# A change to a kernel

A Trainium2 kernel in raw Bass. Each change is traced through the code before it is run; then its result is given, and at the end why.

## The inputs

From the reference program:

~~~python
kernel_name = 'mk_macaron_d1_jaxref_r8_b7d470'
_drawn_inputs = setup_inputs
def setup_inputs(seed: int=0):
    np.random.seed(seed)
    _w = jnp.asarray
    def _L0_attn_setup():
        import jax, jax.numpy as jnp
        import numpy as np
        B, T, C = (4, 512, 128)
        H = 16
        D = C // H
        W_SCALE = 0.02
        key = jax.random.key(seed)
        ks = jax.random.split(key, 9)
        inp = {'x': jax.random.normal(ks[0], (B, T, C), dtype=jnp.float32)}
        for i, nm in enumerate(['q', 'k', 'v', 'o']):
            inp[f'W{nm}'] = jax.random.normal(ks[1 + i], (C, C), dtype=jnp.float32) * W_SCALE
            inp[f'b{nm}'] = jnp.zeros((C,), dtype=jnp.float32)
        return inp
    _L0_attn_in = _L0_attn_setup()
    def _L0_ffn_setup():
        import jax, jax.numpy as jnp
        import numpy as np
        E = 8
        K = 2
        CAP_FACTOR = 1.0
        key = jax.random.key(seed)
        k0, k1, k2, k3 = jax.random.split(key, 4)
        B, S, M, H = (4, 256, 128, 512)
        x = jax.random.normal(k0, (B, S, M), jnp.float32)
        wg = jax.random.normal(k1, (M, E), jnp.float32) * 0.02
        w1 = jax.random.normal(k2, (E, M, H), jnp.float32) * 0.02
        b1 = jnp.zeros((E, H), jnp.float32)
        w2 = jax.random.normal(k3, (E, H, M), jnp.float32) * 0.02
        b2 = jnp.zeros((E, M), jnp.float32)
        return {'x': x, 'wg': wg, 'w1': w1, 'b1': b1, 'w2': w2, 'b2': b2}
    _L0_ffn_in = _L0_ffn_setup()
    _d = {'L0_attn_x': _L0_attn_in['x'], 'L0_attn_Wq': _L0_attn_in['Wq'], 'L0_attn_bq': _L0_attn_in['bq'], 'L0_attn_Wk': _L0_attn_in['Wk'], 'L0_attn_bk': _L0_attn_in['bk'], 'L0_attn_Wv': _L0_attn_in['Wv'], 'L0_attn_bv': _L0_attn_in['bv'], 'L0_attn_Wo': _L0_attn_in['Wo'], 'L0_attn_bo': _L0_attn_in['bo'], 'L0_ffn_wg': _L0_ffn_in['wg'], 'L0_ffn_w1': _L0_ffn_in['w1'], 'L0_ffn_b1': _L0_ffn_in['b1'], 'L0_ffn_w2': _L0_ffn_in['w2'], 'L0_ffn_b2': _L0_ffn_in['b2']}
    _x0 = _d['L0_attn_x']
    _d['L0_attn_x'] = jax.random.normal(jax.random.fold_in(jax.random.key(seed), 1), (8, 512, 128), dtype=_x0.dtype)
    del _x0
    return _d
def setup_inputs(seed=0):
    import zlib
    import numpy as np
    out = dict(_drawn_inputs(seed))
    spreads = {'L0_attn_bq': (0.0, 2.0),
     'L0_attn_bk': (0.0, 2.0),
     'L0_attn_bv': (0.0, 0.369),
     'L0_attn_bo': (0.0, 0.1),
     'L0_ffn_b1': (0.0, 0.381),
     'L0_ffn_b2': (0.0, 0.1)}
    factors = {'L0_attn_Wq': 37.826, 'L0_attn_Wk': 23.844, 'L0_attn_Wv': 8.0}
    for name, (base, spread) in spreads.items():
        noise = np.random.default_rng([zlib.crc32(name.encode()), seed]).standard_normal(out[name].shape)
        drawn = base * np.exp(spread * noise) if base else spread * noise
        out[name] = jnp.asarray(drawn.astype(out[name].dtype))
    for name, factor in factors.items():
        out[name] = (out[name] * factor).astype(out[name].dtype)
    return out
~~~

## The kernel

This version passes the check below. Parts that the changes do not touch are left out, as marked.

~~~python
import concourse.bass as bass
from concourse import mybir
from contextlib import ExitStack
F32 = mybir.dt.float32
F32R = mybir.dt.float32r
BF16 = mybir.dt.bfloat16
I32 = mybir.dt.int32
ALU = mybir.AluOpType
ACT = mybir.ActivationFunctionType
AX = mybir.AxisListType.X
P = 128
NB, SEQ, C = 8, 512, 128
N = NB * SEQ
NT = N // P
GT = SEQ // P
NG = NT // GT
E, K, H = 8, 2, 512
HC = H // P
LD = 12
EARLY = (NG // 2, NG - 2)
XB = 4
RB = 4
CAP = K * N // E
NCH = CAP // P
NSB = E * CAP // 512
HEADS, HD = 16, 8
EPS = 1e-5
FAR = -3e38
RSQRT_SEED = 1597463007.0
NEG_EIGHTH_SEED = RSQRT_SEED - 3 * 2.0 ** 23 - 2.0 ** 31
class Chain:
    def __init__(self, eng, sem):
        self.eng, self.sem, self.n, self.turns = eng, sem, 0, 0
    def add(self, ins):
        ins.then_inc(self.sem, 1)
        self.n += 1
    def wait(self, n=None):
        self.eng.wait_ge(self.sem, self.turns + (self.n if n is None else n))
    def then(self, ins):
        self.add(ins)
        self.wait()
    def enter(self, i, count):
        self.start, self.count, self.turns = self.n, count, i * count
    def leave(self, turns):
        assert self.n - self.start == self.count, (self.n - self.start, self.count)
        self.n, self.turns = self.start + turns * self.count, 0
def macaron(nc, x_in, Wq, bq, Wk, bk, Wv, bv, Wo, bo, wg, w1, b1, w2, b2, out):
    ctx = ExitStack()
    with ctx:
        def sb(name, shape, dt=F32):
            return ctx.enter_context(nc.sbuf_tensor(name, shape, dt))
        def scoped(stage, name, shape, dt=F32):
            return stage.enter_context(nc.sbuf_tensor(name, shape, dt))
        def sem(name):
            return ctx.enter_context(nc.semaphore(name))
        def sems(name, n):
            return [sem(f"{name}{i}") for i in range(n)]
        xf = x_in.rearrange("b s c -> (b s) c")
        of = out.rearrange("b s c -> (b s) c")
        xn_dram = nc.dram_tensor("xn_dram", (N, C), F32, kind="Internal").ap()
        y_dram = nc.dram_tensor("y_dram", (E * CAP, C), F32, kind="Internal").ap()
        def rows(dram, at, tiles=GT):
            return dram[bass.ds(at, tiles * P), :].rearrange("(t p) c -> p t c", p=P)
# ... lines 64 to 78 left out
        WT = sb("WT", [P, 4, C])
# ... lines 80 to 95 left out
        gate = sb("gate", [P, K, NT])
        slot = sb("slot", [P, K, NT], I32)
        gidx = sb("gidx", [P, E * NCH], I32)
        bank = [ctx.enter_context(nc.psum_tensor(f"bank{i}", [P, 512], F32)) for i in range(8)]
# ... lines 100 to 132 left out
        inverse_done = sem("inverse_done")
        gathered = sems("gathered", 4)
        w_loaded = sems("w_loaded", 2)
        xT_ready = sem("xT_ready")
        xh_ready = sem("xh_ready")
        xl_ready = sem("xl_ready")
        h_ready = sems("h_ready", HC)
        hf_ready = sems("hf_ready", HC)
# ... lines 141 to 150 left out
        def row_scalars(ch, dve, t0, t1, others=iter(())):
            ts = slice(t0, t1)
            st, v, half, y, a = stats[:, ts], *(nw[:, q, ts] for q in range(4))
            def then(ins):
                ch.add(ins)
                done = ch.n
                next(others, None)
                ch.wait(done)
            ch.wait()
# ... lines 160 to 162 left out
            ch.add(dve.tensor_tensor(a, a, a, ALU.mult))
            then(dve.tensor_scalar(mean[:, ts], half, 0.5, None, ALU.mult))
            then(dve.scalar_tensor_tensor(a, a, C / 4, y, ALU.mult, ALU.add))
            then(dve.tensor_scalar(a, a, 1.0 / C, None, ALU.mult))
            ch.add(dve.tensor_scalar(v, a, EPS, None, ALU.add))
            then(dve.tensor_scalar(half, a, -0.5, -0.5 * EPS, ALU.mult, ALU.add))
            then(dve.tensor_scalar(y.bitcast(I32), v.bitcast(I32), -0.5, RSQRT_SEED, ALU.mult, ALU.add))
# ... lines 170 to 174 left out
        def row_statistics(ch, dve, groups):
            for g in groups:
                dve.wait_ge(x_arrived[g % 4], 16 * (g // 4 + 1))
                for t in range(GT * g, GT * g + GT):
                    ch.add(dve.bn_stats(stats[:, t], x_sb[:, t]))
                    yield
        NBIAS = E * HC + E + 1
        def turn_bank(g):
            return bank[0] if g % 2 == 0 else bank[1]
        def transpose_weights(pe):
            pe.wait_ge(small_in[0], 64)
            for j in range(4):
                nc.tensor.transpose(bank[4][:, j * P:(j + 1) * P], wraw[:, j], ident[:])
            pe.wait_ge(small_in[1], 16 * 6)
            nc.tensor.transpose(bank[5][:, 0:NBIAS], brows[:], ident[0:NBIAS, 0:NBIAS]).then_inc(WT_ps, 1)
        PARTS = (0, 3, 6, NG)
        def logit_bank(g):
            return bank[2] if g < PARTS[1] else bank[6] if g < PARTS[2] else bank[7]
        def bias_pairs(dve, ch):
            dve.wait_ge(small_in[1], 16 * 6)
            ch.then(dve.tensor_copy(bhi[:], brow[:]))
            ch.add(dve.tensor_tensor(blo[:], brow[:], bhi[:].bitcast(F32), ALU.subtract))
            ch.then(dve.tensor_scalar(bsum[:], bhi[:].bitcast(F32), part01[:, 0:1], None, ALU.mult))
            ch.then(dve.scalar_tensor_tensor(bpair[:], blo[:].bitcast(F32), part01[:, 1:2], bsum[:], ALU.mult, ALU.add))
        class Route:
            def __init__(self, f, stage):
# ... lines 201 to 211 left out
                self.cum = new("cum", [P, E, K * NT])
                self.base = new("base", [P, K * NT])
                self.at = new("at", [P, K * NT])
                self.at_i = new("at_i", [P, K * NT], I32)
                self.valid = new("valid", [P, K * NT])
                self.slotf = new("slotf", [P, K * NT])
                self.lof = new("lof", [P, K * NT])
                self.hif = new("hif", [P, K * NT])
                self.hi_oh = new("hi_oh", [P, K * NT, NCH])
# ... lines 221 to 228 left out
            def sync(self, sp):
                f = self.f
                for g in range(NG):
                    sp.wait_ge(norm_dve, NG * f + g + 1)
                    sp.wait_ge(norm_act, NG * f + g + 1)
                    sp.dma_start(rows(xn_dram, g * SEQ), self.xns[:, g % XB]).then_inc(xn_stored[g % XB], 16)
                    if f == 0 and g >= RB:
                        sp.wait_ge(exp_lo, g - RB + 1)
                        load_expert(sp, g)
# ... lines 238 to 248 left out
            def buffer_free(self, eng, g):
                G = NG * self.f + g
                if g >= XB:
                    eng.wait_ge(xn_stored[g % XB], 16 * (G // XB))
                    eng.wait_ge(turned, G - XB + 1)
            def scalar_norm(self, act, between=lambda g: None):
                f = self.f
                def norm(g):
                    act.wait_ge(rstd_done, 2 * f + (1 if g < EARLY[f] else 2))
                    self.buffer_free(act, g)
                    t = GT * g + GT - 1
                    nc.scalar.activation(self.xns[:, g % XB, GT - 1], x_sb[:, t], ACT.Identity,
                                         bias=nmr[:, t:t + 1], scale=rstd[:, t:t + 1]).then_inc(norm_act, 1)
                def xnT_out(g):
                    act.wait_ge(turned, NG * f + g + 1)
                    if g >= 2:
                        act.wait_ge(logits_done, NG * f + g - 1)
                    nc.scalar.copy(self.xnT[:, g % 2], turn_bank(g)[:]).then_inc(xnT_ready, 1)
                def logT_out(g):
                    act.wait_ge(logits_done, NG * f + g + 1)
                    if g >= 2:
                        act.wait_ge(logits_turned, NG * f + g - 1)
                    nc.scalar.copy(self.logT[:, g % 2], bank[3 + g % 2][0:E]).then_inc(logT_ready, 1)
# ... lines 272 to 281 left out
            def scalar_gate(self, act):
                act.wait_ge(gap_done, self.f + 1)
                nc.scalar.activation(self.e2[:], self.gap[:], ACT.Exp).then_inc(exp_gap, 1)
            def tensor(self, pe):
                f = self.f
                def turn(g):
                    pe.wait_ge(norm_dve, NG * f + g + 1)
                    pe.wait_ge(norm_act, NG * f + g + 1)
                    if g >= 2:
                        pe.wait_ge(xnT_ready, NG * f + g - 1)
                    for t in range(GT):
                        last = nc.tensor.transpose(turn_bank(g)[:, t * P:(t + 1) * P], self.xns[:, g % XB, t], ident[:])
                    last.then_inc(turned, 1)
                def logits(g):
                    pe.wait_ge(xnT_ready, NG * f + g + 1)
                    if g >= 2:
                        pe.wait_ge(logT_ready, NG * f + g - 1)
                    nc.tensor.matmul(bank[3 + g % 2][0:E], wg_sb[:], self.xnT[:, g % 2], start=True, stop=True).then_inc(logits_done, 1)
                def logits_back(g):
                    pe.wait_ge(logT_ready, NG * f + g + 1)
                    for t in range(GT * g, GT * g + GT):
                        last = nc.tensor.transpose(logit_bank(g)[:, t * E:(t + 1) * E], self.logT[:, g % 2, (t % GT) * P:(t % GT + 1) * P], ident[0:E, 0:E])
                    last.then_inc(logits_turned, 1)
                turn(0)
                for g in range(NG):
                    if g + 1 < NG:
                        turn(g + 1)
                    logits(g)
                    if g >= 1:
                        logits_back(g - 1)
                logits_back(NG - 1)
                if f == 0:
                    transpose_weights(pe)
                if f == 0:
                    pe.wait_ge(WT_sb, 2)
                pe.wait_ge(gap_done, f + 1)
                flat = self.choice[:].rearrange("p e k t -> p (e k t)")
                nc.tensor.matmul(bank[3][:], tri[:], flat, start=True, stop=True)
                nc.tensor.matmul(bank[4][:], ones_bf[:], flat, start=True, stop=True).then_inc(counts_done, 1)
                for q in range(4):
                    Q = 4 * f + q
                    pe.wait_ge(hi_ready, Q + 1)
                    for j in range(16):
                        if j < LD and j % 4 == 0:
                            pe.wait_ge(lo_ready, LD // 4 * Q + j // 4 + 1)
                        elif j == LD:
                            pe.wait_ge(lo_act, Q + 1)
                        last = nc.tensor.matmul(bank[5][0:E * NCH, 0:P], self.hi_tok[:, 16 * q + j], self.lo[:, q % 2, j],
                                                start=(q == 0 and j == 0), stop=(q == 3 and j == 15))
                    last.then_inc(lo_used, 1)
                pe.wait_ge(tokens_copied, f + 1)
                nc.tensor.transpose(bank[0][:, 0:E * NCH], self.tok[:], ident[0:E * NCH, 0:E * NCH]).then_inc(inverse_done, 1)
            def gpsimd_columns(self, gp):
                f = self.f
                gp.wait_ge(hi_known, f + 1)
                for k in range(K):
                    mine = self.hi_oh[:, k * NT:(k + 1) * NT]
                    nc.gpsimd.tensor_tensor(mine, mine, token_id[:].unsqueeze(2).to_broadcast([P, NT, NCH]), ALU.mult).then_inc(hi_step, 1)
                gp.wait_ge(hi_step, K * (f + 1))
                by_pair = self.choice[:].rearrange("p e k t -> p (k t) e")
                for q in range(4):
                    js = slice(16 * q, 16 * q + 16)
                    nc.gpsimd.tensor_tensor(self.hi_tok[:, js].rearrange("p j (e h) -> p j e h", e=E),
                                            by_pair[:, js].unsqueeze(3).to_broadcast([P, 16, E, NCH]),
                                            self.hi_oh[:, js].unsqueeze(2).to_broadcast([P, 16, E, NCH]), ALU.mult).then_inc(hi_ready, 1)
            def scalar_rows(self, act, ch):
                f = self.f
                act.wait_ge(slots_known, f + 1)
                for q in range(4):
                    Q = 4 * f + q
                    for j in range(16 - LD):
                        at = 16 * q + LD + j
                        ch.add(nc.scalar.activation(self.away[:, q % 2, j], iota_lo[:], ACT.Abs, bias=self.nlof[:, at:at + 1]))
                    ch.wait()
                    if Q >= 2:
                        act.wait_ge(lo_used, Q - 1)
                    nc.scalar.activation(self.lo[:, q % 2, LD:], self.away[:, q % 2], ACT.Relu, bias=1.0, scale=-1.0).then_inc(lo_act, 1)
            def top2(self, dve, ch, part):
                ts = slice(GT * PARTS[part], GT * PARTS[part + 1])
                n = ts.stop - ts.start
                L, w, top = self.L[:, ts], self.w[:, ts], self.top[:, ts]
                bt = lambda a: a.unsqueeze(2).to_broadcast([P, n, E])
                oh = [self.choice[:, :, k, ts].rearrange("p e t -> p t e") for k in range(K)]
                ch.then(dve.tensor_copy(L, logit_bank(PARTS[part])[:, ts.start * E:ts.stop * E].rearrange("p (t e) -> p t e", e=E)))
                for k in range(K):
                    mk = (self.m if k == 0 else self.m2)[:, ts]
                    ch.then(dve.tensor_reduce(mk, L, AX, ALU.max))
                    ch.then(dve.tensor_tensor(w, L, bt(mk), ALU.is_equal))
                    ch.then(dve.tensor_tensor(w, w, prefer[:].unsqueeze(1).to_broadcast([P, n, E]), ALU.mult))
                    ch.then(dve.tensor_reduce(top, w, AX, ALU.max))
                    ch.then(dve.tensor_tensor(oh[k], w, bt(top), ALU.is_equal))
                    if k == 0:
                        ch.then(dve.scalar_tensor_tensor(L, oh[0], FAR, L, ALU.mult, ALU.add))
            def vector(self, dve, ch):
                f = self.f
                for g in range(NG):
                    if g == 3:
                        row_scalars(ch, dve, GT * EARLY[f], NT)
                    self.buffer_free(dve, g)
                    for t in range(GT * g, GT * g + GT - 1):
                        last = dve.tensor_scalar(self.xns[:, g % XB, t % GT], x_sb[:, t], mean[:, t:t + 1], rstd[:, t:t + 1], ALU.subtract, ALU.mult)
                    last.then_inc(norm_dve, 1)
                if f == 0:
                    dve.wait_ge(consts, 1)
                    bias_pairs(dve, ch)
                for part in range(len(PARTS) - 1):
                    dve.wait_ge(logits_turned, NG * f + PARTS[part + 1])
                    self.top2(dve, ch, part)
                m, m2, gap, e2, choice = self.m, self.m2, self.gap, self.e2, self.choice
                dve.tensor_tensor(gap[:], m2[:], m[:], ALU.subtract).then_inc(gap_done, 1)
                ek = lambda a: a.unsqueeze(2).to_broadcast([P, E, K * NT])
                ch2 = choice[:].rearrange("p e k t -> p e (k t)")
                by_tok = lambda a: a.rearrange("p e j -> p j e")
                ch.add(dve.memset(self.cum[:, 0, 0:1], 0.0))
                ch.then(dve.tensor_tensor(self.pos[:], ch2, ek(expert_base[:]), ALU.mult))
                ch.then(dve.tensor_reduce(self.base[:], by_tok(self.pos[:]), AX, ALU.add))
                dve.wait_ge(counts_done, f + 1)
                fl = lambda a: a.rearrange("p e j -> p (e j)")
                ch.then(dve.tensor_tensor_scan(fl(self.cum[:])[:, 1:], bank[4][:, 0:E * K * NT - 1], fl(carry[:])[:, 1:], 0.0, ALU.add, ALU.mult))
                ch.then(dve.scalar_tensor_tensor(fl(self.cum[:]), bank[3][:], -1.0, fl(self.cum[:]), ALU.add, ALU.add))
                ch.then(dve.tensor_tensor(self.pos[:], self.cum[:], ch2, ALU.mult))
                ch.then(dve.tensor_reduce(self.at[:], by_tok(self.pos[:]), AX, ALU.add))
                ch.add(dve.tensor_copy(self.at_i[:], self.at[:]))
                ch.then(dve.tensor_scalar(self.valid[:], self.at[:], float(CAP), None, ALU.is_lt))
                ch.add(dve.tensor_scalar(self.at_i[:], self.at_i[:], P - 1, None, ALU.bitwise_and))
                ch.then(dve.tensor_tensor(self.slotf[:], self.at[:], self.valid[:], ALU.mult))
                ch.add(dve.tensor_copy(self.lof[:], self.at_i[:]))
                ch.then(dve.tensor_tensor(slot[:].rearrange("p k t -> p (k t)"), self.slotf[:], self.base[:], ALU.add))
                ch.then(dve.tensor_tensor(self.hif[:], self.at[:], self.lof[:], ALU.subtract))
                dve.tensor_scalar(self.nlof[:], self.lof[:], -1.0, None, ALU.mult).then_inc(slots_known, 1)
                dve.tensor_tensor(self.hi_oh[:], self.hif[:].unsqueeze(2).to_broadcast([P, K * NT, NCH]),
                                  iota_hi[:].unsqueeze(1).to_broadcast([P, K * NT, NCH]), ALU.is_equal).then_inc(hi_known, 1)
                for q in range(4):
                    Q = 4 * f + q
                    if Q >= 2:
                        dve.wait_ge(lo_used, Q - 1)
                    for j in range(LD):
                        last = dve.tensor_scalar(self.lo[:, q % 2, j], iota_lo[:], self.lof[:, 16 * q + j:16 * q + j + 1], None, ALU.is_equal)
                        if j % 4 == 3:
                            last.then_inc(lo_ready, 1)
                dve.wait_ge(exp_gap, f + 1)
                gf = lambda k: gate[:, k]
                ch.then(dve.tensor_scalar(self.top[:], e2[:], 1.0, None, ALU.add))
                ch.then(dve.reciprocal(gap[:], self.top[:]))
                vk = lambda k: self.valid[:, k * NT:(k + 1) * NT]
                ch.add(dve.scalar_tensor_tensor(gf(0), gap[:], 0.5, vk(0), ALU.mult, ALU.mult))
                ch.then(dve.tensor_tensor(e2[:], e2[:], gap[:], ALU.mult))
                ch.then(dve.scalar_tensor_tensor(gf(1), e2[:], 0.5, vk(1), ALU.mult, ALU.mult))
                dve.wait_ge(lo_used, 4 * (f + 1))
                dve.tensor_copy(self.tok[:], bank[5][0:E * NCH, 0:P]).then_inc(tokens_copied, 1)
                dve.wait_ge(inverse_done, f + 1)
                ch.then(dve.tensor_copy(gidx[:], bank[0][:, 0:E * NCH]))
        class Experts:
            def __init__(self, f, stage):
                self.f, self.b = f, NSB * f
                new = lambda name, shape, dt=F32: scoped(stage, f"{name}_{f}", shape, dt)
                self.xg = new("xg", [P, 4, GT, C])
                self.xh = new("xh", [P, 2, 512], F32R)
                self.xl = new("xl", [P, 2, 512], F32R)
                self.hf = new("hf", [P, HC, 512])
                self.hh = new("hh", [P, 2, HC, 512], F32R)
                self.hl = new("hl", [P, 2, HC, 512], F32R)
                self.yT = new("yT", [P, 512])
                self.y_sb = new("y_sb", [P, 2, GT, C])
            def schedule(self, eng, step):
                step(0, 0)
                step(0, 1)
                if self.f == 0:
                    for r in range(2, 6):
                        step(0, r)
                with eng.Fori(1 if self.f == 0 else 0, 3) as i:
                    for r in range(2, 6):
                        step(i, r)
                for r in range(2, 6):
                    step(3, r)
            @staticmethod
            def has(i, r, d):
                if isinstance(i, int):
                    return 0 <= 4 * i + r - d < NSB
                return True
            def sync(self, sp):
                def step(i, r):
                    s = 4 * i + r
                    if self.has(i, r, 2):
                        sp.wait_ge(y_ready, self.b + s - 1)
                        sp.dma_start(rows(y_dram, (s - 2) * 512), self.y_sb[:, r % 2]).then_inc(y_stored[r % 2], 16)
                    if r % 2 == 0 and not (isinstance(i, int) and (s < 2 or s + 2 >= NSB)):
                        slot_ = (r // 2 + 1) % 2
                        sp.wait_ge(hl_free, self.b + s)
                        sp.dma_start(wst[slot_][:].bitcast(F32), wres[:, bass.ds(2 * i + r // 2 + 1, 1)].rearrange("p a w n -> p (a w) n").bitcast(F32)).then_inc(w_loaded[slot_], 16)
                        sp.wait_ge(yT_ready, self.b + s)
                        sp.dma_start(bst[slot_][:], bcol[:, bass.ds((2 * i + r // 2 + 1) * (HC + 1), HC + 1)]).then_inc(w_loaded[slot_], 16)
                self.schedule(sp, step)
                for u in range(2):
                    sp.wait_ge(y_stored[u], 16 * NSB // 2 * (self.f + 1))
            def gpsimd(self, gp):
                for s in range(NSB):
                    S = self.b + s
                    if S >= 4:
                        gp.wait_ge(xT_ready, S - 3)
                    for t in range(GT):
                        j = GT * s + t
                        gp.indirect_dma_start(out=self.xg[:, s % 4, t], out_offset=None, in_=xn_dram,
                                              in_offset=bass.IndirectOffsetOnAxis(ap=gidx[:, j:j + 1], axis=0)).then_inc(gathered[s % 4], 16)
            def tensor(self, pe):
                f, b = self.f, self.b
                def turn(i, r):
                    pe.wait_ge(gathered[r % 4], 64 * (4 * f + i + r // 4 + 1))
                    pe.wait_ge(xl_ready, b + 4 * i + r)
                    for t in range(GT):
                        last = nc.tensor.transpose(bank[0][:, t * P:(t + 1) * P], self.xg[:, r % 4, t], ident[:])
                    last.then_inc(xT_ready, 1)
                def up(i, r, c):
                    w = wst[(r // 2) % 2]
                    s = 4 * i + r
                    if c == 0:
                        pe.wait_ge(xl_ready, b + s + 1)
                        pe.wait_ge(w_loaded[(r // 2) % 2], 32 * (4 * f + i + r // 4 + 1))
                    pe.wait_ge(hf_ready[c], b + s)
                    at = slice(c * P, (c + 1) * P)
                    nc.tensor.matmul(bank[1 + c][:], w[:, 0, at], self.xh[:, r % 2], start=True, stop=False)
                    nc.tensor.matmul(bank[1 + c][:], w[:, 0, at], self.xl[:, r % 2], start=False, stop=False)
                    nc.tensor.matmul(bank[1 + c][:], w[:, 2, at], self.xh[:, r % 2], start=False, stop=True).then_inc(h_ready[c], 1)
                def down(i, r, c):
                    w = wst[(r // 2) % 2]
                    s = 4 * i + r
                    pe.wait_ge(hl_ready[c], b + s + 1)
                    sums = bank[5 + 2 * (r % 2)]
                    if c == 0 and not (isinstance(i, int) and b + s < 2):
                        pe.wait_ge(yT_ready, b + s - 1)
                    at = slice(c * P, (c + 1) * P)
                    nc.tensor.matmul(sums[:], w[:, 1, at], self.hh[:, r % 2, c], start=(c == 0), stop=False)
                    nc.tensor.matmul(sums[:], w[:, 1, at], self.hl[:, r % 2, c], start=False, stop=False)
                    last = nc.tensor.matmul(sums[:], w[:, 3, at], self.hh[:, r % 2, c], start=False, stop=(c == HC - 1))
                    if c == HC - 1:
                        last.then_inc(hl_free, 1)
                def back(i, r):
                    s = 4 * i + r
                    pe.wait_ge(yT_ready, b + s + 1)
                    pe.wait_ge(y_ready, b + s)
                    for t in range(GT):
                        last = nc.tensor.transpose(bank[6][:, t * P:(t + 1) * P], self.yT[:, t * P:(t + 1) * P], ident[:])
                    last.then_inc(ytr_ready, 1)
                def step(i, r):
                    for c in range(HC):
                        if self.has(i, r, 0):
                            up(i, r, c)
                        if c == 1 and self.has(i, r, 2):
                            back(i, r - 2)
                        if self.has(i, r, 1):
                            down(i, r - 1, c)
                        if c == 0 and self.has(i, r, -1):
                            turn(i, r + 1)
                turn(0, 0)
                self.schedule(pe, step)
            def scalar(self, act):
                f, b = self.f, self.b
                def high(i, r):
                    act.wait_ge(xT_ready, b + 4 * i + r + 1)
                    nc.scalar.copy(self.xh[:, r % 2], bank[0][:]).then_inc(xh_ready, 1)
                def step(i, r):
                    s = 4 * i + r
                    if self.has(i, r, 2):
                        act.wait_ge(hl_free, b + s - 1)
                        act.wait_ge(ytr_ready, b + s - 2)
                        nc.scalar.activation(self.yT[:], bank[5 + 2 * (r % 2)][:], ACT.Identity,
                                             bias=bst[(r // 2 + 1) % 2][:, HC:HC + 1]).then_inc(yT_ready, 1)
                    for c in range(HC):
                        if self.has(i, r, 0):
                            act.wait_ge(h_ready[c], b + s + 1)
                            act.wait_ge(hl_ready[c], b + s)
                            bias = bst[(r // 2) % 2][:, c:c + 1]
                            one = nc.scalar.activation(self.hf[:, c], bank[1 + c][:], ACT.Relu, bias=bias)
                            if c == HC - 1:
                                one = nc.scalar.activation(self.hh[:, r % 2, c], bank[1 + c][:], ACT.Relu, bias=bias)
                            one.then_inc(hf_ready[c], 1)
                        if c == 0 and self.has(i, r, -1):
                            high(i, r + 1)
                high(0, 0)
                self.schedule(act, step)
            def vector(self, dve):
                f, b = self.f, self.b
                def low(i, r):
                    dve.wait_ge(xh_ready, b + 4 * i + r + 1)
                    dve.tensor_tensor(self.xl[:, r % 2], bank[0][:], self.xh[:, r % 2].bitcast(F32), ALU.subtract).then_inc(xl_ready, 1)
                def step(i, r):
                    s = 4 * i + r
                    here = self.has(i, r, 0)
                    def h_high(c):
                        dve.wait_ge(hf_ready[c], b + s + 1)
                        dve.tensor_copy(self.hh[:, r % 2, c], self.hf[:, c]).then_inc(hh_ready[c], 1)
                    def h_low(c):
                        if c < HC - 1:
                            dve.wait_ge(hh_ready[c], b + s + 1)
                        else:
                            dve.wait_ge(hf_ready[c], b + s + 1)
                        dve.tensor_tensor(self.hl[:, r % 2, c], self.hf[:, c], self.hh[:, r % 2, c].bitcast(F32), ALU.subtract).then_inc(hl_ready[c], 1)
# ... lines 579 to 589 left out
                    if here:
                        h_high(1)
                        h_high(2) if False else None
                        h_low(1)
                        h_high(2)
# ... lines 595 to 623 left out
        class Gather:
            def __init__(self, stage, f):
                self.f = f
                self.yg = scoped(stage, f"yg_{f}", [P, 2, K, GT, C])
            def gpsimd(self, gp):
                f = self.f
                for n in range(NG):
                    u = n % 2
                    for k in range(K):
                        if f * NG + n >= 2:
                            gp.wait_ge(yg_used[k], NG * f + n - 1)
                        for t in range(GT):
                            gp.indirect_dma_start(out=self.yg[:, u, k, t], out_offset=None, in_=y_dram,
                                                  in_offset=bass.IndirectOffsetOnAxis(ap=slot[:, k, GT * n + t:GT * n + t + 1], axis=0)).then_inc(yg_in[2 * u + k], 16)
        class Attention:
            STEPS = NG + 3
# ... lines 640 to 660 left out
                def turn_out(n):
                    pe.wait_ge(att_ready, n + 1)
                    if n >= 1:
                        pe.wait_ge(attT_ready, n)
                    for t in range(GT):
                        last = nc.tensor.transpose(bank[6][:, t * P:(t + 1) * P], self.att[:, n % 2, t], ident[:])
                    last.then_inc(att_turned, 1)
                def turn(n):
                    pe.wait_ge(an_ready, n + 1)
                    if n >= 1:
                        pe.wait_ge(anT_ready, n)
                    for t in range(GT):
                        last = nc.tensor.transpose(bank[0][:, t * P:(t + 1) * P], self.an[:, n % 2, t], ident[:])
                    last.then_inc(an_turned, 1)
                def project(n):
                    pe.wait_ge(attT_ready, n + 1)
                    if n >= 1:
                        pe.wait_ge(x_summed, n)
                    for t in range(GT):
                        at = slice(t * P, (t + 1) * P)
                        nc.tensor.matmul(bank[7][:, at], self.attT[:, n % 2, at], WT[:, 3], start=True, stop=False)
                        last = nc.tensor.matmul(bank[7][:, at], ones2[:], bpair[:, 2], start=False, stop=True)
                    last.then_inc(o_ready, 1)
                def keysum(n):
                    pe.wait_ge(k_rows, n + 1)
                    pe.wait_ge(v_copied, n + 1)
                    if n == 0:
                        pe.wait_ge(ones_col, 1)
                    else:
                        pe.wait_ge(att_ready, n)
                    for t in range(GT):
                        last = nc.tensor.matmul(bank[4][:, 0:C + 1], self.kk[:, n % 2, t], self.vv[:, n % 2, t], start=(t == 0), stop=(t == GT - 1))
                    last.then_inc(keysum_ready, 1)
                def q(n):
                    pe.wait_ge(anT_ready, n + 1)
                    if n >= 1:
                        pe.wait_ge(q_parts, n)
                    nc.tensor.matmul(bank[1][:], WT[:, 0], self.anT[:, n % 2], start=True, stop=True).then_inc(q_ready, 1)
                def query(n):
                    pe.wait_ge(kv_masked, 2 * n + 2)
                    pe.wait_ge(qT_ready, n + 1)
                    if n >= 1:
                        pe.wait_ge(att_ready, n)
                    for t in range(GT):
                        at = slice(t * P, (t + 1) * P)
                        nc.tensor.matmul(bank[5][:, at], self.qT[:, n % 2, at], self.kv[:, n % 2, 0:C], start=True, stop=True)
                        last = nc.tensor.matmul(bank[4][:, 256 + t * HEADS:256 + (t + 1) * HEADS], self.qT[:, n % 2, at],
                                                self.kv[:, n % 2, C:C + HEADS], start=True, stop=True)
                    last.then_inc(num_ready, 1)
                def kv(n):
                    if n >= 1:
                        pe.wait_ge(k_parts, n)
                        pe.wait_ge(v_copied, n)
                    for w in (0, 1):
                        for t in range(GT):
                            at = slice(t * P, (t + 1) * P)
                            nc.tensor.matmul(bank[2 + w][:, at], self.anT[:, n % 2, at], WT[:, 1 + w], start=True, stop=False)
                            last = nc.tensor.matmul(bank[2 + w][:, at], ones2[:], bpair[:, w], start=False, stop=True)
                        last.then_inc(kv_ready, 1)
# ... lines 720 to 736 left out
                def attT_out(n):
                    act.wait_ge(att_turned, n + 1)
                    if n >= 2:
                        act.wait_ge(o_ready, n - 1)
                    nc.scalar.copy(self.attT[:, n % 2], bank[6][:]).then_inc(attT_ready, 1)
                def norm(n):
                    act.wait_ge(an_scale, n + 1)
                    if n >= 2:
                        act.wait_ge(an_turned, n - 1)
                    for t in range(GT):
                        last = nc.scalar.activation(self.an[:, n % 2, t], x_sb[:, GT * n + t], ACT.Identity,
                                                    bias=self.rsa[:, n % 2, 1, t:t + 1], scale=self.rsa[:, n % 2, 0, t:t + 1])
                    last.then_inc(an_ready, 1)
                def anT_out(n):
                    act.wait_ge(an_turned, n + 1)
                    if n >= 2:
                        act.wait_ge(kv_ready, 2 * (n - 1))
                    nc.scalar.copy(self.anT[:, n % 2], bank[0][:]).then_inc(anT_ready, 1)
                def q_act(n):
                    u = n % 2
                    act.wait_ge(q_ready, n + 1)
                    if n >= 2:
                        act.wait_ge(qT_ready, n - 1)
                    nc.scalar.activation(self.qe[:, u], bank[1][:], ACT.Relu, bias=nbq[:], scale=-1.0).then_inc(q_split, 1)
                    nc.scalar.activation(self.qr[:, u], bank[1][:], ACT.Relu, bias=bcol[:, NBIAS - 1:NBIAS])
                    act.wait_ge(q_split, n + 1)
                    nc.scalar.activation(self.qe[:, u], self.qe[:, u], ACT.Exp, scale=-1.0).then_inc(q_parts, 1)
                def k_act(n):
                    u = n % 2
                    act.wait_ge(kv_ready, 2 * n + 1)
                    if n >= 2:
                        act.wait_ge(k_rows, n - 1)
                    nc.scalar.activation(self.ke[:, u], bank[2][:], ACT.Relu, scale=-1.0).then_inc(k_split, 1)
                    nc.scalar.activation(self.kr[:, u], bank[2][:], ACT.Relu)
                    act.wait_ge(k_split, n + 1)
                    nc.scalar.activation(self.ke[:, u], self.ke[:, u], ACT.Exp, scale=-1.0).then_inc(k_parts, 1)
                def v_out(n):
                    act.wait_ge(kv_ready, 2 * n + 2)
                    if n >= 2:
                        act.wait_ge(keysum_ready, n - 1)
                    nc.scalar.copy(self.vv[:, n % 2, :, 0:C], bank[3][:].rearrange("p (t c) -> p t c", c=C)).then_inc(v_copied, 1)
# ... lines 778 to 787 left out
            def vector(self, dve, ch):
                def add_rows(n, k, t):
                    if t == 0:
                        dve.wait_ge(yg_in[2 * (n % 2) + k], 64 * (n // 2 + 1))
                        if k == 1:
                            dve.wait_ge(yg_used[0], n + 1)
                    at = GT * n + t
                    one = dve.scalar_tensor_tensor(x_sb[:, at], self.yg[:, n % 2, k, t], gate[:, k, at:at + 1], x_sb[:, at], ALU.mult, ALU.add)
                    if t == GT - 1:
                        one.then_inc(yg_used[k], 1)
                def an_statistics(n):
                    dve.wait_ge(yg_used[1], n + 1)
                    if n >= 2:
                        dve.wait_ge(an_ready, n - 1)
                    for t in range(GT):
                        last = dve.bn_stats(self.sta[:, n % 2, t], x_sb[:, GT * n + t])
                    last.then_inc(an_stats, 1)
                def scale_steps(n):
# ... lines 806 to 812 left out
                    ch.wait(done)
                    ch.add(dve.tensor_scalar(v, self.agg[:, u, :, 1], EPS, None, ALU.add))
                    done = ch.n
                    yield
# ... lines 817 to 837 left out
                def k_sum(n):
                    dve.wait_ge(k_parts, n + 1)
                    if n >= 2:
                        dve.wait_ge(keysum_ready, n - 1)
                    dve.tensor_tensor(self.kk[:, n % 2].rearrange("p t c -> p (t c)"), self.ke[:, n % 2], self.kr[:, n % 2], ALU.add).then_inc(k_rows, 1)
                def q_sum(n):
                    dve.wait_ge(q_parts, n + 1)
                    if n >= 2:
                        dve.wait_ge(num_ready, n - 1)
                    dve.tensor_tensor(self.qT[:, n % 2], self.qe[:, n % 2], self.qr[:, n % 2], ALU.add).then_inc(qT_ready, 1)
                def kv_mask(n):
                    u = n % 2
                    dve.wait_ge(keysum_ready, n + 1)
                    if n >= 2:
                        dve.wait_ge(num_ready, n - 1)
                    dve.tensor_tensor(self.kv[:, u, 0:C], bank[4][:, 0:C], block_mask[:], ALU.mult).then_inc(kv_masked, 1)
                    dve.tensor_tensor(self.kv[:, u, C:C + HEADS], head_mask[:], bank[4][:, C:C + 1].to_broadcast([P, HEADS]), ALU.mult).then_inc(kv_masked, 1)
                def den_max(n):
                    dve.wait_ge(num_ready, n + 1)
                    dve.tensor_scalar(self.den[:, n % 2], bank[4][:, 256:256 + GT * HEADS].rearrange("p (t h) -> p t h", h=HEADS), 1e-6, None, ALU.max).then_inc(den_step, 1)
                def den_inverse(n):
                    dve.wait_ge(den_step, 2 * n + 1)
                    dve.reciprocal(self.den[:, n % 2], self.den[:, n % 2]).then_inc(den_step, 1)
                def divide(n):
                    u = n % 2
                    dve.wait_ge(den_step, 2 * n + 2)
                    if n >= 2:
                        dve.wait_ge(att_turned, n - 1)
                    dve.tensor_tensor(self.att[:, u].rearrange("p t (h d) -> p (t h) d", d=HD), bank[5][:].rearrange("p (a d) -> p a d", d=HD),
                                      self.den[:, u].rearrange("p t h -> p (t h)").unsqueeze(2).to_broadcast([P, GT * HEADS, HD]), ALU.mult).then_inc(att_ready, 1)
                def residual(n):
                    dve.wait_ge(o_ready, n + 1)
                    xb = x_sb[:, GT * n:GT * n + GT]
                    dve.tensor_tensor(xb, bank[7][:].rearrange("p (t c) -> p t c", c=C), xb, ALU.add).then_inc(x_summed, 1)
                def statistics(n):
                    dve.wait_ge(x_summed, n + 1)
                    for t in range(GT * n, GT * n + GT):
                        ch.add(dve.bn_stats(stats[:, t], x_sb[:, t]))
# ... lines 876 to 878 left out
                for s in range(self.STEPS):
# ... lines 880 to 884 left out
                    scale = scale_steps(s) if front else iter(())
                    next(scale, None)
                    if s == 0:
                        for _ in scale:
                            pass
                    for k in range(K):
                        for t in range(GT):
                            if s + 1 < NG:
                                add_rows(s + 1, k, t)
                            next(scale, None)
                        if k == 0 and middle:
                            kv_mask(s - 2)
                    for _ in scale:
# ... lines 898 to 910 left out
                statistics(NG - 1)
        chain = [None]
        def dve_chain(dve):
            if chain[0] is None:
                chain[0] = Chain(dve, dve_step)
            chain[0].eng = dve
            return chain[0]
        act_steps = [None]
        def act_chain(act):
            if act_steps[0] is None:
                act_steps[0] = Chain(act, act_step)
            act_steps[0].eng = act
            return act_steps[0]
        with ExitStack() as stage, nc.Block() as block:
# ... lines 925 to 928 left out
            def load_expert(eng, e):
                eng.dma_start(wexp_raw[:, e % RB, 0], w1[e]).then_inc(exp_raw_in[e], 16)
                eng.dma_start(wexp_raw[:, e % RB, 1].rearrange("p (c m) -> p c m", m=C), w2[e].rearrange("(c p) m -> p c m", p=P)).then_inc(exp_raw_in[e], 16)
            @block.sync
            def _(sp):
                for g in range(NG):
                    if g >= 4:
                        sp.wait_ge(x_arrived[g % 4], 16)
                    sp.dma_start(x_sb[:, g * GT:(g + 1) * GT, :], rows(xf, g * SEQ)).then_inc(x_arrived[g % 4], 16)
                for e in range(RB):
                    load_expert(sp, e)
                route.sync(sp)
            @block.gpsimd
            def _(gp):
# ... lines 943 to 950 left out
                fl = dict(allow_small_or_imprecise_dtypes=True)
                ch.add(nc.gpsimd.affine_select(out=ident[:], in_=ident[:], compare_op=ALU.not_equal, fill=1.0, base=0, pattern=[[-1, P]], channel_multiplier=1))
                ch.add(nc.gpsimd.affine_select(out=tri[:], in_=tri[:], compare_op=ALU.is_ge, fill=0.0, base=0, pattern=[[1, P]], channel_multiplier=-1))
                ch.add(nc.gpsimd.affine_select(out=part01[:], in_=part01[:], compare_op=ALU.not_equal, fill=1.0, base=0, pattern=[[-1, 2]], channel_multiplier=1))
                ch.add(nc.gpsimd.memset(carry[:, :, 0:1], 0.0))
                ch.then(nc.gpsimd.affine_select(out=head_mask[:], in_=head_mask[:], compare_op=ALU.is_ge, fill=0.0, base=0, pattern=[[-HD, HEADS]], channel_multiplier=1))
                ch.then(nc.gpsimd.affine_select(out=head_mask[:], in_=head_mask[:], compare_op=ALU.is_ge, fill=0.0, base=HD - 1, pattern=[[HD, HEADS]], channel_multiplier=-1))
                ch.add(nc.gpsimd.tensor_copy(block_mask[:].rearrange("p (h d) -> p h d", d=HD), head_mask[:].unsqueeze(2).to_broadcast([P, HEADS, HD])))
                ch.add(nc.gpsimd.iota(iota_lo[:], pattern=[[1, P]], base=0, channel_multiplier=0, **fl))
                ch.add(nc.gpsimd.iota(prefer[:], pattern=[[-1, E]], base=E, channel_multiplier=0, **fl))
                ch.add(nc.gpsimd.iota(iota_hi[:], pattern=[[P, NCH]], base=0, channel_multiplier=0, **fl))
                ch.add(nc.gpsimd.iota(expert_base[:], pattern=[[CAP, E]], base=0, channel_multiplier=0, **fl))
                ch.then(nc.gpsimd.iota(token_id[:], pattern=[[P, NT]], base=0, channel_multiplier=1, **fl))
                nc.gpsimd.tensor_copy(ones2[:], ones_row[:]).then_inc(consts, 1)
                for j, W in enumerate((Wq, Wk, Wv, Wo)):
# ... lines 966 to 977 left out
            def _(act):
                act.dma_start(wg_sb[:], wg).then_inc(small_in[2], 16)
                def high_part(e):
                    act.wait_ge(exp_raw_in[e], 32)
                    nc.scalar.copy(wres[:, e, 0:2], wexp_raw[:, e % RB]).then_inc(exp_hi, 1)
                route.scalar_norm(act, lambda g: high_part(g - 1) if 1 <= g <= RB else None)
                act.wait_ge(WT_ps, 1)
                nc.scalar.copy(WT[:].rearrange("p w c -> p (w c)"), bank[4][:]).then_inc(WT_sb, 1)
# ... lines 986 to 995 left out
            def _(pe):
                pe.wait_ge(consts, 1)
                pe.wait_ge(small_in[2], 16)
                route.tensor(pe)
            @block.vector
            def _(dve):
                ch = dve_chain(dve)
                for _ in row_statistics(ch, dve, range(EARLY[0])):
                    pass
                late = row_statistics(ch, dve, range(EARLY[0], NG))
                row_scalars(ch, dve, 0, GT * EARLY[0], late)
                for _ in late:
                    pass
                route.vector(dve, ch)
# ... lines 1010 to 1013 left out
                def _(sp):
                    experts.sync(sp)
                @block.gpsimd
                def _(gp):
                    experts.gpsimd(gp)
                @block.tensor
                def _(pe):
                    experts.tensor(pe)
                @block.scalar
                def _(act):
                    experts.scalar(act)
                @block.vector
                def _(dve):
                    experts.vector(dve)
# ... lines 1028 to 1032 left out
            def _(gp):
                nc.gpsimd.memset(attention.vv[:, :, :, C:C + 1], 1.0).then_inc(ones_col, 1)
                gather.gpsimd(gp)
            @block.tensor
            def _(pe):
                attention.tensor(pe)
            @block.scalar
            def _(act):
                attention.scalar(act)
            @block.vector
            def _(dve):
                attention.vector(dve, dve_chain(dve))
# ... lines 1045 to 1047 left out
            def _(sp):
                route.sync(sp)
            @block.scalar
            def _(act):
                route.scalar_norm(act)
                route.scalar_gate(act)
                route.scalar_rows(act, act_chain(act))
            @block.gpsimd
            def _(gp):
                route.gpsimd_columns(gp)
            @block.tensor
            def _(pe):
                route.tensor(pe)
            @block.vector
            def _(dve):
                route.vector(dve, dve_chain(dve))
# ... lines 1064 to 1068 left out
            def _(gp):
                gather.gpsimd(gp)
# ... lines 1071 to 1086 left out
            def _(sp):
                for n in range(NG):
                    sp.wait_ge(yg_used[1], NG + n + 1)
                    sp.dma_start(rows(of, n * SEQ), last[:, n % 2]).then_inc(out_stored[n % 2], 16)
                for u in range(2):
                    sp.wait_ge(out_stored[u], 16 * NG // 2)
_INS = ["L0_attn_x", "L0_attn_Wq", "L0_attn_bq", "L0_attn_Wk", "L0_attn_bk", "L0_attn_Wv", "L0_attn_bv", "L0_attn_Wo",
        "L0_attn_bo", "L0_ffn_wg", "L0_ffn_w1", "L0_ffn_b1", "L0_ffn_w2", "L0_ffn_b2"]
_OUTS = [((8, 512, 128), "float32")]
def kernel(**inputs):
# ... lines 1097 to 1102 left out
    for name in _INS:
        a = _np.ascontiguousarray(inputs[name])
        arrays[f"in_{name}"] = a
        args.append(nc.dram_tensor(f"in_{name}", a.shape, _mybir.dt.from_np(a.dtype), kind="ExternalInput").ap())
    for i, (shape, dtype) in enumerate(_OUTS):
        args.append(nc.dram_tensor(f"out_{i}", shape, _mybir.dt.from_np(_np.dtype(dtype)), kind="ExternalOutput").ap())
# ... lines 1109 to 1112 left out
~~~

## The check

Each version is built for the chip and then run in the instruction-level simulator with its race detector on. The run must end, and the outputs must be finite and agree with the reference within bounds. A version can fail by a data race, a semaphore race, a deadlock, NaN or inf, wrong values, a read of memory that it has not written, or a refusal by the build. The simulator fills memory that was never written with NaN and refuses most reads of bytes that still belong to an earlier tile.

## Change 1, to the kernel above

~~~diff
--- before.py
+++ after.py
@@ -383,10 +383,11 @@
                     last.then_inc(norm_dve, 1)
                 if f == 0:
                     dve.wait_ge(consts, 1)
-                    bias_pairs(dve, ch)
                 for part in range(len(PARTS) - 1):
                     dve.wait_ge(logits_turned, NG * f + PARTS[part + 1])
                     self.top2(dve, ch, part)
+                    if f == 0 and part == 0:
+                        bias_pairs(dve, ch)
                 m, m2, gap, e2, choice = self.m, self.m2, self.gap, self.e2, self.choice
                 dve.tensor_tensor(gap[:], m2[:], m[:], ALU.subtract).then_inc(gap_done, 1)
                 ek = lambda a: a.unsqueeze(2).to_broadcast([P, E, K * NT])
@@ -401,12 +402,9 @@
                 ch.then(dve.scalar_tensor_tensor(fl(self.cum[:]), bank[3][:], -1.0, fl(self.cum[:]), ALU.add, ALU.add))
                 ch.then(dve.tensor_tensor(self.pos[:], self.cum[:], ch2, ALU.mult))
                 ch.then(dve.tensor_reduce(self.at[:], by_tok(self.pos[:]), AX, ALU.add))
-                ch.add(dve.tensor_copy(self.at_i[:], self.at[:]))
-                ch.then(dve.tensor_scalar(self.valid[:], self.at[:], float(CAP), None, ALU.is_lt))
-                ch.add(dve.tensor_scalar(self.at_i[:], self.at_i[:], P - 1, None, ALU.bitwise_and))
-                ch.then(dve.tensor_tensor(self.slotf[:], self.at[:], self.valid[:], ALU.mult))
-                ch.add(dve.tensor_copy(self.lof[:], self.at_i[:]))
-                ch.then(dve.tensor_tensor(slot[:].rearrange("p k t -> p (k t)"), self.slotf[:], self.base[:], ALU.add))
+                ch.then(dve.tensor_copy(self.at_i[:], self.at[:]))
+                ch.then(dve.tensor_scalar(self.at_i[:], self.at_i[:], P - 1, None, ALU.bitwise_and))
+                ch.then(dve.tensor_copy(self.lof[:], self.at_i[:]))
                 ch.then(dve.tensor_tensor(self.hif[:], self.at[:], self.lof[:], ALU.subtract))
                 dve.tensor_scalar(self.nlof[:], self.lof[:], -1.0, None, ALU.mult).then_inc(slots_known, 1)
                 dve.tensor_tensor(self.hi_oh[:], self.hif[:].unsqueeze(2).to_broadcast([P, K * NT, NCH]),
@@ -419,6 +417,9 @@
                         last = dve.tensor_scalar(self.lo[:, q % 2, j], iota_lo[:], self.lof[:, 16 * q + j:16 * q + j + 1], None, ALU.is_equal)
                         if j % 4 == 3:
                             last.then_inc(lo_ready, 1)
+                ch.then(dve.tensor_scalar(self.valid[:], self.at[:], float(CAP), None, ALU.is_lt))
+                ch.then(dve.tensor_tensor(self.slotf[:], self.at[:], self.valid[:], ALU.mult))
+                ch.then(dve.tensor_tensor(slot[:].rearrange("p k t -> p (k t)"), self.slotf[:], self.base[:], ALU.add))
                 dve.wait_ge(exp_gap, f + 1)
                 gf = lambda k: gate[:, k]
                 ch.then(dve.tensor_scalar(self.top[:], e2[:], 1.0, None, ALU.add))
@@ -486,9 +487,14 @@
             def tensor(self, pe):
                 f, b = self.f, self.b
                 def turn(i, r):
-                    pe.wait_ge(gathered[r % 4], 64 * (4 * f + i + r // 4 + 1))
-                    pe.wait_ge(xl_ready, b + 4 * i + r)
-                    for t in range(GT):
+                    first = isinstance(i, int) and 4 * i + r == 0
+                    if not first:
+                        pe.wait_ge(gathered[r % 4], 64 * (4 * f + i + r // 4 + 1))
+                    if b or not first:
+                        pe.wait_ge(xl_ready, b + 4 * i + r)
+                    for t in range(GT):
+                        if first:
+                            pe.wait_ge(gathered[0], 64 * 4 * f + 16 * (t + 1))
                         last = nc.tensor.transpose(bank[0][:, t * P:(t + 1) * P], self.xg[:, r % 4, t], ident[:])
                     last.then_inc(xT_ready, 1)
                 def up(i, r, c):
~~~

### Trace

**Step 1. The diff in order.**
- Hunk 1: `bias_pairs(dve, ch)` moves from before the part loop to after `top2` of part 0, with f == 0 only. It touches brow, bhi, blo, bsum, bpair, part01, `small_in[1]` and the chain semaphore.
- Hunk 2: `at_i`, its mask and `lof` become three chained instructions. `valid`, `slotf` and `slot` leave this place.
- Hunk 3: `valid`, `slotf` and `slot` are computed after the `lo` loop and before the `exp_gap` wait.
- Hunk 4: PE `turn` gets a `first` case. Its one wait on `gathered` becomes four waits on `gathered[0]`, at 16, 32, 48 and 64 above 256·f. The `xl_ready` wait is dropped for f = 0. It touches xg slot 0, bank 0 and `xT_ready`.

**Step 2. Moved bias work: who reads the results?**
`bpair` is read by `project` and `kv` in Attention, in a later block than the one that runs `route.vector` for f = 0. `brow` is guarded by `dve.wait_ge(small_in[1], 16 * 6)`, which moves with the function. `part01` is covered by `dve.wait_ge(consts, 1)`, which stays ahead of the loop. Inside the function, `bhi` is waited for before `blo` and `bsum`, and `bsum` before `bpair`. `blo` is issued with `ch.add`, but the following `ch.then` waits for a count that includes it. The order holds.

**Step 3. Could the move block the Vector engine in a cycle?**
The wait on `small_in[1]` now follows `logits_turned` ≥ PARTS[1] = 3. That semaphore is raised by DMAs. PE needs it in `transpose_weights` too, after `logits_back(NG - 1)`. Issue of those DMAs is in partly omitted gpsimd lines (966 to 977), and nothing printed ties them to Vector progress. Parts 1 and 2 wait for `logits_turned` 6 and 8, which PE raises without waiting for top2. The banks are 2, 6 and 7 for the three parts, so PE does not need part 0 to be drained. No cycle appears.

**Step 4. Chain counts.**
In f = 0 the chain has `turns` 0 and `wait()` uses `self.n`, which grows in code order. Reordering keeps issue and count consistent. A `then` waits for all earlier chain increments, which all come from the Vector engine. The replaced `add` calls only gain waits.

**Step 5. Hunk 2 dependencies.**
`self.at` comes from a `then` reduce. `at_i` is then copied and waited for, masked in place and waited for, and `lof` is copied and waited for. `hif` reads `at` and `lof` and is itself waited for. `nlof` reads `lof`, which is complete, and raises `slots_known`. `hi_oh` reads `hif`, which is complete. The operands are the old ones with the same dtypes, so `bitwise_and` on int32 is unchanged. Each read has a completed writer.

**Step 6. Hunk 3: does anything read `valid` or `slot` between the old and new places?**
The instructions that `slots_known`, `hi_known` and `lo_ready` release read `nlof`, `hi_oh`, `choice` and `lo`. None reads `valid`, `slotf` or `slot`. The gates read `vk(k)` after `ch.then` on `valid`, two further `then` calls and more. `self.at` and `self.base` are not rewritten in between. `slot` is read by `Gather.gpsimd` in a later block, after the f = 0 experts. In f = 1 the previous readers of `slot` are the gathers of the earlier block. The Vector reads of `yg` in Attention consumed all of them through `yg_in` waits. This hunk is ordered.

**Step 7. Hunk 4, which calls take `first`?**
`first` needs an int i and 4i + r == 0. `turn(0, 0)` meets it. All the others are called as `turn(i, r + 1)` with r ≥ 0, so 4i + r + 1 ≥ 1, and the Fori variable is not an int. Once per f, `first` is true. With CAP = 2·4096/8 = 1024 and NCH = 8, NSB = 8·1024/512 = 16. Each f adds four visits × 64 = 256 to `gathered[0]`, which equals `64 * 4 * f`. The base is right.

**Step 8. The dropped `xl_ready` wait.**
For f = 0, b = 0, and the old wait was for ≥ 0, which is always met. For f = 1, b = 16 is truthy, so the wait for 16 stays. Nothing is lost.

**Step 9. Do the values 16, 32, 48 and 64 identify the gathers?**
The Pool engine issues, for s = 0, four gathers back to back: `for t in range(GT): ... in_=xn_dram ... .then_inc(gathered[s % 4], 16)`. For S < 4 there is no `xT_ready` wait, and there is no wait between t = 0 and t = 3. All four can be in flight on the one semaphore `gathered[0]`. The next user, s = 4, waits for `xT_ready` ≥ 1, so it cannot add to the confusion; the four gathers of s = 0 alone matter.

PE waits for ≥ 16 and then transposes `self.xg[:, 0, 0]`. The Trainium skill, DMA page, says a DMA's 16 increments are separate +1 writes by up to 16 engines which finish independently, and that two DMAs in flight on one semaphore let the later one's early completions fill the earlier one's count. For example, engines 0 to 7 may finish gathers 0 and 1, giving 8 + 8 = 16, while engines 8 to 15 have not landed gather 0. The wait at 16 passes with half of gather 0 missing.

Could the shared Pool queue close this? The same page says that two DMAs through the same engine and queue are not ordered as data, and nothing orders DMAs across the 16 engines. One queue does not close it.

**Step 10. Trips by number.**
At t = 0 the threshold is 16 of a possible 64, so 48 other increments can supply it. At t = 1 it is 32 of 64, at t = 2 it is 48 of 64. At t = 3 it is 64 of 64, and only this one is unambiguous. In f = 1 they are 272, 288, 304 and 320 on a base of 256, with the same ambiguity in the first three. The old single wait for 64 (or 320) needed every increment and had none.

**Step 11. How do the other shared DMA semaphores compare?**
`x_arrived[g % 4]` is used twice, and sync waits for 16 before it issues the second load. `small_in[0]` is read at 64, `exp_raw_in[e]` at 32, `w_loaded` at multiples of 32 and `yg_in` at multiples of 64, each for a full set. The new waits alone stop in the middle of a set issued with no wait between its members.

**Step 12. Remaining check on bank 0.**
Four transposes write separate 128-column ranges of bank 0, and `xT_ready` rises on the last. The Scalar copy waits for it. Adding waits between the transposes changes nothing there.

**Step 13. Weighing.**
Hunks 1 to 3 are ordered by the chain waits and the block sequence. Hunk 4 leaves waits at 16, 32 and 48 that different gathers' increments can meet. The structure is present on every schedule, whereas a stale read of `xg` is its possible consequence. The forecast is a semaphore race on `gathered[0]` at the first transposes of the experts block for f = 0, with a data race on `xg` as the nearest alternative label.

Verdict before the run: it fails with a semaphore race (chance of passing: 6 in 100).

### Result

The version failed with a semaphore race.

~~~text
SemaphoreRace: PE (I-1192) waits for semaphore $150 gathered0 >= 16, which can be met by Pool (I-987) (incremented it to 16) and also by Pool (I-996) (incremented it to 64): on hardware the wait may pass after either.
~~~

## Trying a fix

Steps 9 and 10 already found this fault: PE's wait for gathered0 >= 16 is the t = 0 wait in `turn`, which Pool I-987 (to 16) and I-996 (to 64) can each satisfy. The per-tile waits need one semaphore for each gather of s = 0.

~~~diff
--- before.py
+++ after.py
@@ -133,4 +133,5 @@
         inverse_done = sem("inverse_done")
         gathered = sems("gathered", 4)
+        lead_gathered = sems("lead_gathered", GT)
         w_loaded = sems("w_loaded", 2)
         xT_ready = sem("xT_ready")
@@ -484,5 +485,5 @@
                         j = GT * s + t
                         gp.indirect_dma_start(out=self.xg[:, s % 4, t], out_offset=None, in_=xn_dram,
-                                              in_offset=bass.IndirectOffsetOnAxis(ap=gidx[:, j:j + 1], axis=0)).then_inc(gathered[s % 4], 16)
+                                              in_offset=bass.IndirectOffsetOnAxis(ap=gidx[:, j:j + 1], axis=0)).then_inc(lead_gathered[t] if s == 0 else gathered[s % 4], 16)
             def tensor(self, pe):
                 f, b = self.f, self.b
@@ -490,10 +491,11 @@
                     first = isinstance(i, int) and 4 * i + r == 0
                     if not first:
-                        pe.wait_ge(gathered[r % 4], 64 * (4 * f + i + r // 4 + 1))
+                        sets = 4 * f + r // 4 + 1 - (f + 1 if r % 4 == 0 else 0)
+                        pe.wait_ge(gathered[r % 4], 64 * (sets + i))
                     if b or not first:
                         pe.wait_ge(xl_ready, b + 4 * i + r)
                     for t in range(GT):
                         if first:
-                            pe.wait_ge(gathered[0], 64 * 4 * f + 16 * (t + 1))
+                            pe.wait_ge(lead_gathered[t], 16 * (f + 1))
                         last = nc.tensor.transpose(bank[0][:, t * P:(t + 1) * P], self.xg[:, r % 4, t], ident[:])
                     last.then_inc(xT_ready, 1)
~~~

Each lead semaphore gets one gather per f, so 16 and then 32 mean that gather has landed in full. `gathered[0]` now has three sets per f: s = 4 waits for 64 in f = 0 and 256 in f = 1, matching the new arithmetic. New risks are four more semaphores against the limit, and a left-out line that uses the old counts. Hunks 1 to 3 traced clean, so a pass is likely. Chance of passing: 88 in 100.

The patched version passed the check.

The run confirms that the patched waits on `lead_gathered` and the recounted waits on `gathered[0]` pass the check; the patched version was not run on a chip. The patch cures the fault and keeps the change's per-tile start for both f. It gives up no overlap and costs GT = 4 more semaphores. Hunks 1 to 3 ran together with the patched hunk 4, so this run does not prove them singly.

## Why change 1 failed

For a wait for at least a count of DMA increments, an increment that the wait did not count is safe only when it is ordered after the wait, or after the increments that were counted. The later gathers of the s = 0 set were ordered after neither. Before the change one wait asked for the full set, and the s = 4 gathers were held back by `gp.wait_ge(xT_ready, S - 3)`.

A chip would be exposed too: PE could transpose `xg[:, 0, 0]` before all of it has landed.

The trace in hindsight. Step 9 decided it, and its limit to the s = 0 set holds because s = 4 waits for `xT_ready` ≥ 1. The counts of step 10 hold too.

Step 3 rested partly on left-out lines for the issue of the `small_in` DMAs. The patched version keeps hunks 1 to 3, so its pass covers the moved bias work, the chain and the late `slot` under the simulator only. The message does not show the ambiguity at f = 1, which was not run separately.

To carry over. When one wait for a full set of DMAs is split into per-transfer waits on the same semaphore, check whether the issuer keeps several of those DMAs in flight. If it does, only the full total identifies what has landed, even on a single queue; waits for single transfers need a semaphore for each one in flight.
